# A change to a kernel

A Trainium2 kernel in raw Bass. Each change is traced through the code before it is run; then its result is given, and at the end why.

## The inputs

From the reference program:

~~~python
kernel_name = 'mk_recurrent_d1_jaxref_r8_1110f9'
~~~

The reference program's inputs, by name, type and shape:

~~~text
L0_attn_hidden_states: float32 [4, 512, 256]
L0_attn_qkv_w: float32 [3072, 256]
L0_attn_g_w: float32 [2048, 256]
L0_attn_b_w: float32 [16, 256]
L0_attn_gk_w: float32 [16, 256]
L0_attn_conv_w: float32 [3072, 4]
L0_attn_out_norm_w: float32 [128]
L0_attn_o_w: float32 [256, 2048]
L0_ffn_w1: float32 [704, 256]
L0_ffn_w2: float32 [704, 256]
L0_ffn_w3: float32 [256, 704]
~~~

## The kernel

This version passes the check below. Parts that the changes do not touch are left out, as marked.

~~~python
from contextlib import ExitStack
import concourse.bass as bass
from concourse import mybir
F32 = mybir.dt.float32
BF16 = mybir.dt.bfloat16
I32 = mybir.dt.int32
ALU = mybir.AluOpType
ACT = mybir.ActivationFunctionType
AX = mybir.AxisListType
P = 128
NB = 4
HG = 4
NC = 4
SEQ = NC * P
NG = 4
NI = NB * NG
D = 256
KD = D // P
F = 704
FM = 6
FR = F - (FM - 1) * P
NT = 2 * HG + 2
# ... lines 23 to 25 left out
C_ID, C_STR, C_ONES, C_EYE, C_NEG, C_EVEN, C_ODD = 0, 128, 256, 384, 640, 704, 705
C_ALL = 706
C_CAU, C_IND, C_THREE, C_TRI = C_ALL, C_ALL + P, C_ALL + P + HG * P, C_ALL + (2 + HG) * P
C_END = C_TRI + P
class Count:
    def __init__(self, sem, per, step=1, start=0):
        self.sem, self.per, self.step, self.start = sem, per, step, start
    def after(self, n, k):
        return (n * self.per + k) * self.step + self.start
def wait(eng, count, n, k):
    v = count.after(n, k)
    if not isinstance(v, int) or v > count.start:
        eng.wait_ge(count.sem, v)
# ... lines 39 to 61 left out
def ring():
    uses = []
    for stage in ORDER["pe"]:
        name, j, shift = parts_of(stage)
        if name in FREED:
            uses.append((stage, FREED[name][0], j if name == "QR" else j + 1, shift < 0))
        elif f"{name}{j}" in FREED:
            uses.append((f"{name}{j}", FREED[f"{name}{j}"][0], 1, False))
    return uses + [None] * (-len(uses) % BANKS)
# ... lines 71 to 83 stand in the diff
        body(2 * i + 1, 1)
        body(2 * i + 2, 0)
    body(NI - 1, 1)
    body(NI, 0)
RSQRT_STEPS = 3 + 3 * NEWTON
def rsqrt_steps(dve, sem, done, x, h, y, t):
    dve.wait_ge(sem, done)
    dve.tensor_scalar(h, x, -0.5, None, ALU.mult).then_inc(sem, 1)
    dve.tensor_scalar(y.bitcast(I32), x.bitcast(I32), 1, None, ALU.arith_shift_right).then_inc(sem, 1)
    dve.wait_ge(sem, done + 2)
    dve.tensor_scalar(y.bitcast(I32), y.bitcast(I32), -1.0, RSQRT_SEED, ALU.mult, ALU.add).then_inc(sem, 1)
    for i in range(NEWTON):
        dve.wait_ge(sem, done + 3 + 3 * i)
        dve.tensor_tensor(t, y, y, ALU.mult).then_inc(sem, 1)
        dve.wait_ge(sem, done + 4 + 3 * i)
        dve.tensor_tensor(t, t, h, ALU.mult).then_inc(sem, 1)
        dve.wait_ge(sem, done + 5 + 3 * i)
        dve.scalar_tensor_tensor(y, t, 1.5, y, ALU.add, ALU.mult).then_inc(sem, 1)
def attention_kernel(nc, x, wa, cw, bgk, wo, onw, w1t, w2t, w3t, cst, rows, diag, tri_d, out):
    ctx = ExitStack()
    with ctx:
        def sb(name, shape, dt=F32):
            return ctx.enter_context(nc.sbuf_tensor(name, shape, dt))
        def two(name, cols, dt=F32):
            return [sb(f"{name}{j}", [P, cols], dt) for j in range(2)]
        xnT = sb("xnT", [P, KD, NB * SEQ])
        acc = sb("acc", [P, NB * NC * D])
        cs = sb("cs", [P, C_ALL])
# ... lines 112 to 117 left out
        wv = sb("wv", [P, 1])
        KT, Kn, Vn = two("KT", SEQ), two("Kn", SEQ), two("Vn", SEQ)
        QT, SG, BP, PT = two("QT", 4 * SEQ), two("SG", 4 * SEQ), two("BP", 4 * SEQ), two("PT", 4 * SEQ)
        rk, eq2, so = two("rk", NC), two("eq2", 16), two("so", 16)
        wk, sR, dec = two("wk", 16), two("sR", 16), two("dec", 16)
        T, U = sb("T", [P, 4 * SEQ]), two("U", 4 * SEQ)
        OB = sb("OB", [P, 4 * SEQ])
# ... lines 125 to 131 stand in the diff
        gsb = VT
        Xf, X32, X64 = sb("Xf", [P, SEQ]), sb("X32", [P, SEQ]), sb("X64", [P, HG * 64])
        RY = sb("RY", [P, SEQ])
        S, o2 = sb("S", [P, SEQ]), sb("o2", [P, SEQ])
        Kh, OT = two("Kh", SEQ), two("OT", SEQ)
        blkB, blkU, blkt = sb("blkB", [P, 16, 16]), sb("blkU", [P, 16, 16]), sb("blkt", [P, 64])
        blkO = sb("blkO", [P, 16, 32])
        newton = [sqr[0][:, 16 * j:16 * j + 16] for j in range(4)]
        kx, fx, fo = sb("kx", [P, NC]), sb("fx", [P, 16]), sb("fo", [P, 16])
        nhalf = sb("nhalf", [P, 16])
        banks = [ctx.enter_context(nc.psum_tensor(f"bank{j}", [P, 512], F32)) for j in range(8)]
        bX, bZ, bO, bY, bS = banks[3:8]
        def sem(name):
            return ctx.enter_context(nc.semaphore(name))
# ... lines 146 to 154 left out
        X = [QT[t // 8][:, (t % 8) * D:(t % 8 + 1) * D] for t in range(16)]
# ... lines 156 to 163 left out
        with nc.Block() as block:
# ... lines 165 to 170 left out
            def _(sp):
                xv = x.rearrange("(n t p) d -> n p t d", p=P, n=2)
                for j in range(2):
                    sp.dma_start(QT[j][:, :].rearrange("p (t d) -> p t d", d=D), xv[j]).then_inc(s_x, 16)
                sp.dma_start(cs[:, :], cst[:, 0:C_ALL]).then_inc(s_c, 16)
                sp.dma_start(c0, cst[:, C_ALL:C_END]).then_inc(s_c, 16)
                sp.dma_start(bgs, bgk).then_inc(s_bg, 16)
                sp.dma_start(wv[:, :], onw).then_inc(s_bg, 16)
                for q in range(4):
                    sp.wait_ge(s_split, 5)
                    sp.dma_start(rows[q * P:(q + 1) * P], rowp[:, q]).then_inc(s_rows, 16)
                sp.wait_ge(s_rows, 64)
            @block.gpsimd
            def _(pool):
                for t in (Xf, X32, X64, HX, GX):
                    pool.memset(t[:], 0.0).then_inc(s_init, 1)
                pool.memset(acc[:, :], 0.0).then_inc(s_init, 1)
                for t in U:
                    pool.memset(t[:, :], 0.0).then_inc(s_init, 1)
                pool.memset(nhalf[:, :], -0.5).then_inc(s_init, 1)
                pool.wait_ge(s_c, 32)
                pool.wait_ge(s_init, 9)
                for c in range(NC):
                    pool.tensor_copy(GX[:, c, :], c0[:, C_IND - C_ALL:C_IND - C_ALL + 512]).then_inc(s_init, 1)
                    pool.tensor_copy(HX[:, c, :], c0[:, C_THREE - C_ALL:C_THREE - C_ALL + P]).then_inc(s_init, 1)
                pool.tensor_copy(cau[:, :], c0[:, C_CAU - C_ALL:C_CAU - C_ALL + P]).then_inc(s_init, 1)
                pool.tensor_copy(one3[:, :], c0[:, C_THREE - C_ALL:C_THREE - C_ALL + P]).then_inc(s_init, 1)
                pool.tensor_copy(idb[:, :], ident).then_inc(s_init, 1)
            @block.vector
            def _(dve):
                dve.wait_ge(s_x, 32)
                for t in range(16):
                    dve.bn_stats(bst[:, 6 * t:6 * t + 6], X[t]).then_inc(s_ln, 1)
# ... lines 204 to 211 left out
                for t in range(16):
                    if t == 0:
                        dve.wait_ge(s_ln, 33 + RSQRT_STEPS)
                    dve.tensor_scalar(X[t], X[t], mv[:, 2 * t:2 * t + 1], ty[:, t:t + 1],
                                      ALU.subtract, ALU.mult).then_inc(s_ln, 1)
                for q in range(8):
                    if q % 2:
                        dve.wait_ge(s_xt, q + 1)
                        dve.tensor_copy(xnT[:, q // 4, (q % 4) * 512:(q % 4 + 1) * 512], banks[q][:, :]).then_inc(s_xte, 1)
                dve.wait_ge(s_z, 1)
                dve.tensor_copy(zs, banks[0][:, :]).then_inc(s_zc, 1)
                dve.wait_ge(s_zc, 1)
                dve.tensor_scalar(na, zs, -1.0, None, ALU.mult).then_inc(s_zc, 1)
# ... lines 225 to 227 left out
                dve.scalar_tensor_tensor(spl, zs, 0.0, ez, ALU.min, ALU.subtract).then_inc(s_zc, 1)
                dve.wait_ge(s_zc, 3)
                sv = spl.rearrange("p (b c o) -> p b c o", b=NB, c=NC)
                for b in range(NB):
                    for dst, o, f in ((gl, 0, 1.0 / 16.0), (lb, 16, 1.0)):
                        dve.tensor_scalar(dst[:, b * 64:(b + 1) * 64].rearrange("p (g c h) -> p g c h", g=NG, c=NC),
                                          sv[:, b, :, o:o + 16].rearrange("p c (g h) -> p g c h", g=NG),
                                          f, None, ALU.mult).then_inc(s_g, 1)
                dve.wait_ge(s_eg, 2)
                dve.wait_ge(s_g, 8)
                dve.tensor_copy(Gs, banks[1][:, 0:256]).then_inc(s_g, 1)
                dve.tensor_tensor(Hs, lb, banks[1][:, 0:256], ALU.subtract).then_inc(s_g, 1)
                dve.wait_ge(s_g, 10)
                dve.tensor_tensor(Ws, Hs, banks[1][:, 256:512], ALU.add).then_inc(s_w, 1)
                dve.wait_ge(s_bg, 32)
                dve.tensor_scalar(wv[:, :], wv[:, :], 0.5, None, ALU.mult).then_inc(s_w, 1)
# ... lines 244 to 247 left out
                dve.tensor_copy(rp[0], banks[2][:, :].rearrange("p (q t) -> p q t", q=4)).then_inc(s_split, 1)
                dve.wait_ge(s_split, 1)
                dve.tensor_tensor(rf, banks[2][:, :].rearrange("p (q t) -> p q t", q=4), rp[0], ALU.subtract).then_inc(s_split, 1)
# ... lines 251 to 253 left out
                dve.tensor_tensor(rr, rf, rp[1], ALU.subtract).then_inc(s_split, 1)
# ... lines 255 to 257 left out
            def _(act):
                for q in range(0, 8, 2):
                    act.wait_ge(s_xt, q + 1)
                    act.copy(xnT[:, q // 4, (q % 4) * 512:(q % 4 + 1) * 512], banks[q][:, :]).then_inc(s_xte, 1)
                act.wait_ge(s_abs, 1)
                act.activation(ez, na, ACT.Exp).then_inc(s_exp, 1)
                act.wait_ge(s_exp, 1)
                act.activation(ez, ez, ACT.Ln, bias=1.0).then_inc(s_log, 1)
                act.wait_ge(s_cum, 1)
                act.activation(eG[:, :], banks[1][:, 0:256], ACT.Exp).then_inc(s_eg, 1)
                act.activation(eGC[:, :], banks[1][:, 256:512], ACT.Exp).then_inc(s_eg, 1)
                act.wait_ge(s_w, 1)
                act.activation(wK[:, :], Ws, ACT.Exp).then_inc(s_eg, 1)
                act.wait_ge(s_eg, 1)
                act.mul(eG[:, :], eG[:, :], -1.0).then_inc(s_eg, 1)
            @block.tensor
            def _(pe):
                pe.wait_ge(s_c, 32)
                for q in range(8):
                    kk, tq = q // 4, q % 4
                    pe.wait_ge(s_ln, 33 + RSQRT_STEPS + 4 * tq + 4)
                    for j in range(4):
                        mm = pe.transpose(banks[q][:, j * P:(j + 1) * P], X[4 * tq + j][:, kk * P:(kk + 1) * P], ident)
                    mm.then_inc(s_xt, 1)
                pe.wait_ge(s_bg, 32)
                pe.wait_ge(s_xte, 8)
                for t in range(16):
                    for kk in range(KD):
                        mm = pe.matmul(banks[0][:, 32 * t:32 * t + 32], xnT[:, kk, t * P:(t + 1) * P], bgs[:, kk, :],
                                       start=(kk == 0), stop=(kk == KD - 1))
                mm.then_inc(s_z, 1)
                pe.wait_ge(s_g, 8)
                pe.matmul(banks[1][:, 0:256], c0[:, C_TRI - C_ALL:C_TRI - C_ALL + P], gl, start=True, stop=True)
                pe.matmul(banks[1][:, 256:512], cs[:, C_ONES:C_ONES + P], gl, start=True, stop=True).then_inc(s_cum, 1)
                pe.wait_ge(s_g, 10)
# ... lines 293 to 298 stand in the diff
            gate=4, sub=32, x16=4, xm=4, z16=4, t16=4, u32=4, t32=4, x32=4, xe32=4, z32=4, u64=4, x64=4, xe64=4, z64=4, uf=4,
            ks=3, rr=3, y=4, ye=4, o=4, oe=4, su=3, s=3, kh=3, o2=4, sr=4, fx=1, nf=1, clr=3, fs=4, otp=4, ot=4,
            outp=4, acc=4).items()}
        C["outp"].start = C["clr"].start = 1
        for name, per in dict(wkv=1, wq=1, wg=1, cl=1, wol=1, rowl=6, dgw=8, dgr=1, tuw=1, ur=8).items():
# ... lines 304 to 306 left out
        def wait_bank(pe, name, n):
            j, m = RING_AT[name] - BANKS, n
            while True:
                if j < 0:
                    j, m = j + len(RING), m - 1
                    if isinstance(m, int) and m < 0:
                        return
                use = RING[j]
                here = use is not None
                if here and isinstance(m, int):
                    here = 2 <= m < NI + 2 if use[3] else m < NI
                if here:
                    wait(pe, C[use[1]], m - 2 if use[3] else m, use[2])
                    return
                j -= BANKS
        with nc.Block() as block:
            @block.tensor
            def _(pe):
                def project(n, p, t):
                    name = f"P{t}" if t < 6 else f"G{t - 6}"
                    if t in (0, 2, 6):
                        wait(pe, C[{0: "wkv", 2: "wq", 6: "wg"}[t]], n, 1)
                    wait_bank(pe, name, n)
                    for kk in range(KD):
                        mm = pe.matmul(bank(name)[:, :], wt[:, t if t < 6 else t - 4, kk, :], xnT[:, kk, bass.ds((n // NG) * SEQ, SEQ)],
                                       start=(kk == 0), stop=(kk == KD - 1))
                    mm.then_inc(C["proj"].sem, 1)
# ... lines 334 to 346 left out
                def rows_of(src, ready, k, name, done):
                    def go(n, p, _):
                        wait(pe, C[ready], n, k)
                        wait_bank(pe, name, n)
                        t = src[p] if isinstance(src, list) else src
                        for c in range(NC):
                            mm = pe.transpose(bank(name)[:, c * P:(c + 1) * P], t[:, c * P:(c + 1) * P], ident)
                        mm.then_inc(C[done].sem, 1)
# ... lines 355 to 370 left out
                def exponent(n, p, c):
                    wait(pe, C["rowl"], n, 6)
                    wait_bank(pe, f"E{c}", n)
# ... lines 374 to 376 left out
                def row_g(n, p, c):
                    wait_bank(pe, f"QR{c}", n)
                    pe.matmul(bank(f"QR{c}")[:, :], one3[:, :], GX[:, c, :], start=True, stop=True).then_inc(C["qrp"].sem, 1)
# ... lines 380 to 384 left out
                def out_t(n, p, c):
                    wait(pe, C["fs"], n, c + 1)
                    wait_bank(pe, f"OT{c}", n + 2)
# ... lines 388 to 391 left out
                def out_proj(n, p, c):
                    wait(pe, C["ot"], n, c + 1)
                    wait(pe, C["wol"], n, 1)
                    wait_bank(pe, f"OUT{c}", n + 2)
# ... lines 396 to 405 left out
                def la(n, p, c):
                    wait(pe, C["t16"], n, c + 1)
                    wait(pe, C["xe64"], n, c)
                    for h in range(HG):
                        mm = pe.matmul(pair(bX, h, 0), heads(BP[p], c)[:, h, :], half(T, c, 0, 16)[h], start=True, stop=True)
                    mm.then_inc(C["x16"].sem, 1)
# ... lines 412 to 417 stand in the diff
                def lc(n, p, c):
                    wait(pe, C["t32"], n, c + 1)
                    for h in range(HG):
                        mm = pe.matmul(pair(bX, h, 0), heads(BP[p], c)[:, h, :], half(T, c, 0, 32)[h], start=True, stop=True)
                    mm.then_inc(C["x32"].sem, 1)
                def ld(n, p, c):
# ... lines 424 to 439 left out
                def ra(n, p, c):
                    wait(pe, C["s"], n, c)
                    wait(pe, C["oe"], n, c)
                    pe.matmul(bO[:, :], KT[p][:, c * P:(c + 1) * P], S[:, :], start=True, stop=True).then_inc(C["ks"].sem, 1)
# ... lines 444 to 468 left out
                def rd(n, p, c):
                    wait(pe, C["kh"], n, c + 1)
# ... lines 471 to 478 left out
                bodies(pe, "pe", dict(
                    P=project, G=lambda n, p, t: project(n, p, t + 6), GR=gram, GT=gram_t,
                    TK=rows_of(KT, "silu", 1, "TK0", "tkp"), TV=rows_of(VT, "silu", 2, "TV0", "tvp"),
                    SK=stats_k, SQ=stats_q, E=exponent, QR=row_g, QK=qk, OT=out_t, OUT=out_proj,
                    La=la, Lb=lb_, Lc=lc, Ld=ld, Le=le, Lf=lf, Ra=ra, Rb=rb, Rc=rc, Rd=rd))
            @block.scalar
            def _(act):
                def conv_start(n, p, t):
                    if t == 0:
                        wait(act, C["cl"], n, 1)
                    wait(act, C["proj"], n, t + 1)
                    wait(act, C["silu"], n, t - 1)
                    act.copy(xr[t % 2][:, :], bank(f"P{t}")[:, :])
                    act.activation(cacc[t % 2][:, :], bank(f"P{t}")[:, :], ACT.Identity,
                                   scale=cwt[:, t, 3:4]).then_inc(C["raw"].sem, 1)
# ... lines 494 to 498 left out
                    act.activation(th[t % 2][:, :], cacc[t % 2][:, :], ACT.Tanh, scale=0.5).then_inc(C["th"].sem, 1)
# ... lines 500 to 505 left out
                    act.activation(th[h % 2][:, :], bank(f"G{h}")[:, :], ACT.Tanh, scale=0.5).then_inc(C["th"].sem, 1)
# ... lines 507 to 553 left out
                def square_q(n, p, c):
# ... lines 555 to 559 left out
                    act.activation(sqr[c % 2][:, :], QT[p][:, c * SEQ:(c + 1) * SEQ], ACT.Square).then_inc(C["sq"].sem, 1)
                def square_o(n, p, c):
                    wait(act, C["oe"], n, c + 1)
                    wait(act, C["sr"], n, c)
                    act.activation(o2[:, :], OB[:, c * SEQ:(c + 1) * SEQ], ACT.Square).then_inc(C["o2"].sem, 1)
# ... lines 565 to 570 left out
                bodies(act, "act", dict(
                    P=conv_start, H=silu_tanh, G=gate_tanh, GS=gram_scaled, TK=k_rows, TV=v_rows, E=decay,
                    SK=square_k, SQ=square_q, QR=row_decay, Lc=lc, Le=le, Lf=lf, Rb=rb, Rc=rc, Ro=square_o, FS=scale_out))
            @block.vector
            def _(dve):
                def tap(d):
                    def conv(n, p, t):
                        if d == 1:
                            wait(dve, C["raw"], n, t + 1)
# ... lines 580 to 582 left out
                        dve.scalar_tensor_tensor(a[:, d:SEQ], b[:, 0:SEQ - d], cwt[:, t, 3 - d:4 - d], a[:, d:SEQ],
                                                 ALU.mult, ALU.add).then_inc(C["conv"].sem, 1)
                    return conv
                def silu(n, p, t):
                    wait(dve, C["th"], n, t + 1)
                    if t == 0:
                        wait(dve, C["ks"], n - 2, 3)
                        dst = KT[p][:, :]
                    elif t == 1:
                        wait(dve, C["gtp"], n - 1, 1)
                        dst = VT[:, :]
                    else:
                        wait(dve, C["o"], n - 2, 4)
                        dst = QT[p][:, :].rearrange("p (c h t) -> p c h t", c=NC, h=HG)[:, :, t - 2, :]
# ... lines 597 to 599 left out
                    dve.scalar_tensor_tensor(dst, a, 1.0, b, ALU.add, ALU.mult).then_inc(C["silu"].sem, 1)
                def gate(n, p, h):
                    wait(dve, C["th"], n, 7 + h)
                    wait(dve, C["ot"], n - 2, 4)
                    dve.scalar_tensor_tensor(SG[p][:, h * SEQ:(h + 1) * SEQ], th[h % 2][:, :], 1.0, bank(f"G{h}")[:, :],
                                             ALU.add, ALU.mult).then_inc(C["gate"].sem, 1)
                def stats_k(n, p, _):
                    wait(dve, C["stat"], n, 1)
                    dve.tensor_scalar(kx[:, :], bank("SK0")[:, 0:NC], 4e-6, None, ALU.add).then_inc(C["nk"].sem, 1)
                def gram_cols(n, p, _):
# ... lines 610 to 615 left out
                    last.then_inc(C["gr"].sem, 1)
                def stats_q(n, p, _):
                    wait(dve, C["sqp"], n, 4)
                    dve.tensor_scalar(eq2[p][:, :], bank("SQ0")[:, 0:16], OUT_EPS * P, OUT_EPS * P * 4e-6,
                                      ALU.mult, ALU.add).then_inc(C["nq"].sem, 1)
                def weigh(n, p, c):
# ... lines 622 to 624 left out
                    dve.scalar_tensor_tensor(t, bank(f"QK{c}")[:, :], rk[p][:, c:c + 1], t,
                                             ALU.mult, ALU.mult).then_inc(C["pt"].sem, 1)
                def la(n, p, c):
                    wait(dve, C["x16"], n, c + 1)
                    neg = cs[:, C_NEG:C_NEG + 64].unsqueeze(1).to_broadcast([P, HG, 64])
                    dve.tensor_tensor(halves(Xf, 0, 0, 16).rearrange("p (h m) u -> p h m u", h=HG),
                                      bX[:, 0:256].rearrange("p (h m u) -> p h m u", h=HG, m=4),
                                      neg.rearrange("p h (m u) -> p h m u", m=4), ALU.mult).then_inc(C["xm"].sem, 1)
                def lt(n, p, c):
                    if c == 0:
                        wait(dve, C["ur"], n, 8)
                        wait(dve, C["clr"], n - 2, 3)
                    wait(dve, C["x64"], n - 1, c + 1)
# ... lines 638 to 643 stand in the diff
                    dve.transpose(T[:, c * SEQ:(c + 1) * SEQ], U[p][:, c * SEQ:(c + 1) * SEQ]).then_inc(C["t32"].sem, 1)
                def ld(n, p, c):
                    wait(dve, C["z32"], n, c + 1)
                    u = heads(U[p], c)
                    z = bZ[:, 0:256].rearrange("p (h m u) -> p h m u", h=HG, m=2)
                    dve.tensor_copy(u[0:32, :, 32:64], z[0:32, :, 0, :])
                    dve.transpose(heads(T, c)[32:64, :, 0:32], z[0:32, :, 0, :])
                    dve.tensor_copy(u[64:96, :, 96:128], z[64:96, :, 1, :]).then_inc(C["u64"].sem, 1)
                def ra(n, p, c):
                    wait(dve, C["ks"], n, c)
                    wait(dve, C["o"], n, c)
                    wait(dve, C["vn"], n, 1)
                    wait(dve, C["ks_"], n, 3)
                    for h in range(HG):
                        j = 4 * c + h
                        last = dve.scalar_tensor_tensor(RY[:, h * P:(h + 1) * P], bO[:, h * P:(h + 1) * P], sR[p][:, j:j + 1],
                                                        Vn[p][:, c * P:(c + 1) * P], ALU.mult, ALU.add)
                    last.then_inc(C["rr"].sem, 1)
                def rd(n, p, c):
                    wait(dve, C["su"], n, c + 1)
                    wait(dve, C["o"], n, c + 1)
                    if c == 0:
                        dve.tensor_copy(S[:, :], bS[:, :]).then_inc(C["s"].sem, 1)
                    else:
                        wait(dve, C["s"], n, c)
                        for h in range(HG):
                            j = 4 * c + h
                            s = S[:, h * P:(h + 1) * P]
                            last = dve.scalar_tensor_tensor(s, s, dec[p][:, j:j + 1], bS[:, h * P:(h + 1) * P],
                                                            ALU.mult, ALU.add)
                        last.then_inc(C["s"].sem, 1)
                def rs(n, p, c):
                    wait(dve, C["o2"], n, c + 1)
                    dve.tensor_reduce(so[p][:, 4 * c:4 * c + 4], heads(o2), AX.X, ALU.add).then_inc(C["sr"].sem, 1)
                def out_factor(n, p, _):
                    wait(dve, C["sr"], n, 4)
                    wait(dve, C["nq"], n, 1)
                    wait(dve, C["nf"], n - 1, 1)
                    dve.scalar_tensor_tensor(fx[:, :], so[p][:, :], 1.0 / P, eq2[p][:, :], ALU.mult, ALU.add).then_inc(C["fx"].sem, 1)
                def clear(n, p, _):
                    wait(dve, C["y"], n, 4)
                    u = U[p][:, :].rearrange("p (u t) -> p u t", t=P)
                    for b in range(3):
                        dve.memset(u[32 * b:32 * b + 32, :, 32 * b + 32:P], 0.0).then_inc(C["clr"].sem, 1)
                def gated(n, p, c):
                    wait(dve, C["otp"], n, c + 1)
                    wait(dve, C["outp"], n, max(c - 1, 0))
                    sg = SG[p][:, :].rearrange("p (h t) -> p h t", h=HG)[:, :, c * P:(c + 1) * P]
                    dve.scalar_tensor_tensor(heads(OT[c % 2]), bank(f"OT{c}")[:, :].rearrange("p (h t) -> p h t", h=HG),
                                             wv[:, 0:1], sg, ALU.mult, ALU.mult).then_inc(C["ot"].sem, 1)
                def add_out(n, p, c):
# ... lines 695 to 704 stand in the diff
                    wait(pool, C["e"], n, c + 1)
                    if c == 0:
                        wait(pool, C["gr"], n, 1)
                    g = gr[:, c * P:(c + 1) * P].unsqueeze(1).to_broadcast([P, HG, P])
                    pool.tensor_tensor(heads(BP[p], c), heads(PT[p], c), g, ALU.mult).then_inc(C["bp"].sem, 1)
                def q_decay(n, p, c):
# ... lines 711 to 714 left out
                    pool.tensor_tensor(q, q, gr[:, :], ALU.mult).then_inc(C["qt"].sem, 1)
                def invert_blocks(n, p, j):
# ... lines 717 to 722 left out
                    for s in range(15 - 5 * j, 10 - 5 * j, -1):
                        w = 16 - s
                        t = blkt[:, 0:s * w].rearrange("p (r t) -> p r t", r=s)
                        col = blkB[:, 0:s, s:s + 1].to_broadcast([P, s, w])
                        row = blkU[:, s:s + 1, s:16].to_broadcast([P, s, w])
                        wait(pool, sub, n, 1 + 2 * (w - 1))
                        pool.tensor_tensor(t, col, row, ALU.mult).then_inc(sub.sem, 1)
                        wait(pool, sub, n, 2 + 2 * (w - 1))
                        u = blkU[:, 0:s, s:16]
                        pool.tensor_tensor(u, u, t, ALU.subtract).then_inc(sub.sem, 1)
# ... lines 733 to 739 left out
                def norm_k(n, p, _):
# ... lines 741 to 743 left out
                    pool.tensor_tensor(rk[p][:, :], kx[:, :], nhalf[:, 0:NC], ALU.pow).then_inc(C["kn_"].sem, 1)
# ... lines 745 to 748 left out
                    pool.tensor_tensor(by(wk[p][:, :]), by(wK[:, g]), r, ALU.mult).then_inc(C["ks_"].sem, 1)
                    pool.tensor_tensor(by(sR[p][:, :]), by(eG[:, g]), r, ALU.mult).then_inc(C["ks_"].sem, 1)
                    pool.tensor_copy(dec[p][:, :], eGC[:, g]).then_inc(C["ks_"].sem, 1)
                def norm_o(n, p, _):
                    wait(pool, C["fx"], n, 1)
                    wait(pool, C["fs"], n - 1, 4)
                    pool.tensor_tensor(fo[:, :], fx[:, :], nhalf[:, :], ALU.pow).then_inc(C["nf"].sem, 1)
                def k_scaled(n, p, c):
                    wait(pool, C["ks_"], n, 3)
                    wait(pool, C["kn"], n, 1)
                    wait(pool, C["su"], n, c - 1 if c else 0)
                    k = Kn[p][:, c * P:(c + 1) * P].unsqueeze(1).to_broadcast([P, HG, P])
                    pool.tensor_tensor(heads(Kh[c % 2]), k, each(wk[p][:, 4 * c:4 * c + 4]), ALU.mult).then_inc(C["kh"].sem, 1)
                bodies(pool, "pool", dict(E=build_b, QR=q_decay, IV=invert_blocks, SK=norm_k, FN=norm_o, Rk=k_scaled))
            @block.sync
            def _(sp):
                def weights(n, name, lo, hi):
                    wait(sp, C["proj"], n - 1, 2 if lo == 0 else NT)
                    sp.dma_start(wt[:, lo:hi], wa[bass.ds(n % NG, 1), :, lo:hi].rearrange("a p t k o -> (a p) t k o")
                                 ).then_inc(C[name].sem, 16)
                def gate_weights(n):
                    wait(sp, C["proj"], n, 6)
                    sp.dma_start(wt[:, 2:6], wa[bass.ds(n % NG, 1), :, 6:NT].rearrange("a p t k o -> (a p) t k o")
                                 ).then_inc(C["wg"].sem, 16)
                def taps(n):
                    wait(sp, C["conv"], n - 1, 18)
                    sp.dma_start(cwt[:], cw[bass.ds(n % NG, 1)].rearrange("a p t i -> (a p) t i")).then_inc(C["cl"].sem, 16)
# ... lines 776 to 784 left out
                def out_weights(n):
                    wait(sp, C["outp"], n - 1, 4)
                    sp.dma_start(wot[:], wo[bass.ds(n % NG, 1)].rearrange("a p h d -> (a p) h d")).then_inc(C["wol"].sem, 16)
                def blocks_out(n, p):
                    wait(sp, C["bp"], n, 4)
                    for b in range(8):
                        src = BP[p][16 * b:16 * b + 16, :].rearrange("p (u t) -> p u t", t=P)[:, :, 16 * b:16 * b + 16]
                        dst = diag.rearrange("(u b) r t -> b r u t", b=8)[b]
                        sp.dma_start(dst, src).then_inc(C["dgw"].sem, 16)
# ... lines 794 to 801 left out
                def place_inverses(n, p):
                    wait(sp, C["y"], n - 2, 4)
                    wait(sp, C["t32"], n - 2, 4)
                    for b in range(8):
                        lo = 32 * (b // 2)
                        dst = U[p][16 * b:16 * b + 16, :].rearrange("p (u t) -> p u t", t=P)[:, :, lo:lo + 32]
                        src = tri_d.rearrange("(u b) r t -> b r u t", b=8)[b]
                        sp.dma_start(dst, src).then_inc(C["ur"].sem, 16)
# ... lines 810 to 823 left out
                out_weights(0)
                body(-1, 1)
                body(0, 0)
                with sp.Fori(0, (NI - 2) // 2) as i:
                    body(2 * i + 1, 1)
# ... lines 829 to 860 stand in the diff
                        sp.wait_ge(f_fin, t + 1 if c == 0 else t)
                        sp.dma_start(xin[c % 2], x[bass.ds(t * P, P), :]).then_inc(f_xin, 16)
                        sp.wait_ge(f_fin, t + 2)
                        sp.dma_start(out[bass.ds(t * P, P), :], fin[c % 2]).then_inc(f_st, 16)
                sp.wait_ge(f_st, 16 * NB * NC + 16)
            @block.vector
# ... lines 867 to 910 stand in the diff
                        dve.wait_ge(f_dn, b * NC + 1)
                        dve.scalar_tensor_tensor(hid[m], th[m % 2][:, :], 1.0, banks[2 + m % 2][:, :],
                                                 ALU.add, ALU.mult).then_inc(f_hid, 1)
                    for c in range(NC):
                        t = b * NC + c
                        dve.wait_ge(f_tg, t + 1)
                        dve.scalar_tensor_tensor(ug[c % 2], tg[c % 2], 1.0, banks[4 + c % 2][:, 0:D], ALU.add, ALU.mult).then_inc(f_ug, 1)
                        dve.wait_ge(f_ug, 2 * t + 2)
                        dve.scalar_tensor_tensor(ug[c % 2], ug[c % 2], 0.25, acc[:, bass.ds(t * D, D)], ALU.mult, ALU.mult).then_inc(f_ug, 1)
# ... lines 920 to 922 left out
                        dve.tensor_tensor(fin[c % 2], ug[c % 2], xin[c % 2], ALU.add).then_inc(f_fin, 1)
            @block.scalar
            def _(act):
                with act.Fori(0, NB) as b:
                    for m in range(FM):
                        act.wait_ge(f_up, b * FM + m + 1)
                        act.wait_ge(f_hid, b * FM + (m or 1))
                        act.activation(th[m % 2][:, :], banks[m % 2][:, :], ACT.Tanh, scale=0.5).then_inc(f_th, 1)
                    for c in range(NC):
                        t = b * NC + c
                        act.wait_ge(f_dn, t + 2)
                        act.wait_ge(f_ug, 2 * t - 1 if c > 0 else 2 * t + 1)
                        act.activation(tg[c % 2], banks[4 + c % 2][:, 0:D], ACT.Tanh, scale=0.25).then_inc(f_tg, 1)
# ... lines 936 to 949 stand in the diff
                            o = banks[2 * w + m % 2][:, :]
                            for kk in range(KD):
                                for a in range(3):
                                    mm = pe.matmul(o, w12[w][:, kk, m * P:(m + 1) * P], parts[a][:, kk, at],
                                                   start=(kk == 0 and a == 0), stop=(kk == KD - 1 and a == 2))
                        mm.then_inc(f_up, 1)
                    for c in range(NC):
                        t = b * NC + c
                        if c == 0:
                            pe.wait_ge(f_hid, b * FM + FM + 1)
                            pe.wait_ge(f_ug, 2 * t + 1)
# ... lines 961 to 967 stand in the diff
    import numpy as np
    p, t = np.arange(P)[:, None], np.arange(P)[None, :]
    c = np.zeros((P, C_END), np.float32)
# ... lines 971 to 984 left out
def kernel(**inputs):
# ... lines 986 to 1009 left out
    args["diag"] = nc.dram_tensor("diag", (P, 16, 16), F32, kind="Internal").ap()
    args["tri_d"] = nc.dram_tensor("tri_d", (P, 16, 32), F32, kind="Internal").ap()
# ... lines 1012 to 1015 left out
~~~

## The check

Each version is built for the chip and then run in the instruction-level simulator with its race detector on. The run must end, and the outputs must be finite and agree with the reference within bounds. A version can fail by a data race, a semaphore race, a deadlock, NaN or inf, wrong values, a read of memory that it has not written, or a refusal by the build. The simulator fills memory that was never written with NaN and refuses most reads of bytes that still belong to an earlier tile.

## Change 1, to the kernel above

~~~diff
--- before.py
+++ after.py
@@ -71,13 +71,15 @@
 RING = ring()
 RING_AT = {u[0]: j for j, u in enumerate(RING) if u}
 assert not any(u[3] for u in RING[-BANKS:] if u)
-def bodies(eng, name_, stages):
+def bodies(eng, name_, stages, after={}):
     def body(k, parity):
         for stage in ORDER[name_]:
             name, j, shift = parts_of(stage)
             n = k + shift
             if not (isinstance(n, int) and not 0 <= n < NI):
                 stages[name](n, (parity + shift) % 2, j)
+            elif n == NI and stage in after:
+                after[stage]()
     body(-1, 1)
     body(0, 0)
     with eng.Fori(0, (NI - 2) // 2) as i:
@@ -125,7 +127,9 @@
         wt = sb("wt", [P, 6, KD, P])
         wot = sb("wot", [P, HG, D])
         cwt = sb("cwt", [P, 6, 4])
-        xr, cacc, th = two("xr", SEQ), two("cacc", SEQ), two("th", SEQ)
+        taps4 = sb("taps4", [P, 4 * SEQ])
+        xr, cacc = ([taps4[:, (2 * a + j) * SEQ:(2 * a + j + 1) * SEQ] for j in range(2)] for a in range(2))
+        th = two("th", SEQ)
         sqr = two("sqr", SEQ)
         VT = sb("VT", [P, SEQ])
         gr = sb("gr", [P, SEQ])
@@ -293,6 +297,13 @@
                 for q, src in enumerate((Gs, Gs, Hs, Hs)):
                     mm = pe.transpose(banks[2][:, q * P:(q + 1) * P], src[:, (q % 2) * P:(q % 2 + 1) * P], ident)
                 mm.then_inc(s_rt, 1)
+        FP = FM * P
+        raw = [U[0][:, 0:KD * F], wt[:].rearrange("p t k o -> p (t k o)")[:, 0:KD * F]]
+        w3 = [t[:, j * D:(j + 1) * D] for t in (KT[0], Kn[0], Vn[0]) for j in range(2)]
+        w12 = [SG[0][:, j * KD * FP // 2:(j + 1) * KD * FP // 2].bitcast(BF16).rearrange("p (k f) -> p k f", k=KD) for j in range(2)]
+        parts = [t[:, :].bitcast(BF16).rearrange("p (k t) -> p k t", k=KD) for t in (QT[0], BP[0], PT[0])]
+        sums, thr, nthr = sqr[0][:, 0:6], sqr[0][:, 16:19], sqr[0][:, 32:35]
+        f_w, f_sum, f_q, f_lo = (sem(x) for x in ("ffn_w_loaded", "abs_sums", "ternary_steps", "split_low"))
         C = {name: Count(sem(name), per) for name, per in dict(
             proj=NT, raw=6, conv=18, th=6 + HG, silu=6, sq=5, stat=1, sqp=4, nk=1, kn_=1, ks_=3, nq=1,
             tkp=1, kn=1, tvp=1, vn=1, grp=1, gh=1, gtp=1, gr=1, ep=4, e=4, bp=4, qkp=4, pt=4, qrp=3, eq=3, qt=3,
@@ -412,6 +423,12 @@
                 def lb_(n, p, c):
                     wait(pe, C["xm"], n, c + 1)
                     wait(pe, C["uf"], n, c)
+                    if isinstance(n, int) and n == NI - 1 and c == NC - 1:
+                        pe.wait_ge(f_sum, 7)
+                        ones = cs[:, C_ONES:C_ONES + P]
+                        pe.matmul(bZ[:, 256:258], ones, sums[:, 0:2], start=True, stop=True)
+                        for j in range(2, 6):
+                            pe.matmul(bZ[:, 258:259], ones, sums[:, j:j + 1], start=(j == 2), stop=(j == 5))
                     for h in range(HG):
                         mm = pe.matmul(pair(bZ, h, 0), heads(Xf)[:, h, :], half(U[p], c, 1, 16)[h], start=True, stop=True)
                     mm.then_inc(C["z16"].sem, 1)
@@ -638,6 +655,9 @@
                     dve.transpose(T[:, c * SEQ:(c + 1) * SEQ], U[p][:, c * SEQ:(c + 1) * SEQ]).then_inc(C["t16"].sem, 1)
                 def lb_(n, p, c):
                     wait(dve, C["z16"], n, c + 1)
+                    if isinstance(n, int) and n == NI - 1 and c == NC - 1:
+                        dve.tensor_scalar(thr, bZ[:, 256:259], 0.5 / (F * D), 0.5e-8, ALU.mult, ALU.add).then_inc(f_q, 1)
+                        dve.tensor_scalar(nthr, bZ[:, 256:259], -0.5 / (F * D), -0.5e-8, ALU.mult, ALU.add).then_inc(f_q, 1)
                     dve.tensor_tensor(halves(U[p], c, 1, 16), bZ[:, 0:256].rearrange("p (g u) -> p g u", u=16),
                                       halves(U[p], c, 1, 16), ALU.add).then_inc(C["u32"].sem, 1)
                     wait(dve, C["u32"], n, c + 1)
@@ -695,10 +715,62 @@
                     wait(dve, C["outp"], n, c + 1)
                     a = acc[:, bass.ds((n // NG) * (NC * D) + c * D, D)]
                     dve.tensor_tensor(a, bank(f"OUT{c}")[:, 0:D], a, ALU.add).then_inc(C["acc"].sem, 1)
+                def abs_sums(*js):
+                    def go():
+                        if js[0] == 0:
+                            dve.memset(sums, 0.0).then_inc(f_sum, 1)
+                            dve.wait_ge(f_w, 16 * (2 + FM))
+                            dve.wait_ge(f_sum, 1)
+                        for j in js:
+                            src = raw[j] if j < 2 else (KT[0], Kn[0])[j - 2][:, :] if j < 4 else w3[4]
+                            dve.tensor_reduce(sums[:, j:j + 1], src, AX.X, ALU.add, apply_absolute_value=True).then_inc(f_sum, 1)
+                        if js[-1] == 4:
+                            dve.tensor_reduce(sums[0:FR, 5:6], w3[5][0:FR], AX.X, ALU.add, apply_absolute_value=True).then_inc(f_sum, 1)
+                    return go
+                def ternary(j):
+                    def go():
+                        if j < 2:
+                            todo = [(w12[j][:, :, 0:F], raw[j].rearrange("p (k f) -> p k f", k=KD),
+                                     taps4[:, 0:KD * F].rearrange("p (k f) -> p k f", k=KD), P)]
+                        else:
+                            todo = [(t[0:r, 0:w], t[0:r, 0:w], taps4[0:r, i * SEQ:i * SEQ + w], r) for i, (t, r, w) in enumerate(
+                                ((KT[0], P, SEQ), (Kn[0], P, SEQ), (Vn[0], P, D)))]
+                            todo.append((w3[5][0:FR], w3[5][0:FR], taps4[0:FR, 3 * SEQ:3 * SEQ + D], FR))
+                            dve.memset(w3[5][FR:P], 0.0).then_inc(f_q, 1)
+                        done = 2 + 2 * j + (j == 2)
+                        dve.wait_ge(f_q, done)
+                        for i, (dst, src, low, r) in enumerate(todo):
+                            dve.tensor_scalar(low, src, nthr[0:r, j:j + 1], None, ALU.is_lt).then_inc(f_q, 1)
+                            dve.wait_ge(f_q, done + 1 + 2 * i)
+                            dve.scalar_tensor_tensor(dst, src, thr[0:r, j:j + 1], low, ALU.is_gt, ALU.subtract).then_inc(f_q, 1)
+                    return go
+                def pads():
+                    for w in w12:
+                        dve.memset(w[:, :, F:FP], 0.0)
+                def split(q, j):
+                    b, kk = q // KD, q % KD
+                    def go():
+                        if q == 0 and j == 0:
+                            wait(dve, C["o"], NI - 2, 4)
+                            wait(dve, C["proj"], NI - 1, NT)
+                        r, part = (t[:, kk, b * SEQ:(b + 1) * SEQ] for t in (xnT, parts[j]))
+                        if j:
+                            dve.wait_ge(f_lo, 5 * q + 2 * j)
+                        dve.tensor_copy(part, r).then_inc(f_lo, 1)
+                        if j < 2:
+                            dve.wait_ge(f_lo, 5 * q + 2 * j + 1)
+                            dve.tensor_tensor(r, r, part, ALU.subtract).then_inc(f_lo, 1)
+                    return go
+                ffn = {"C" + "abc"[j] + str(q + 1): split(q, j) for q in range(5) for j in range(3)}
+                ffn.update(H2=abs_sums(0), H3=abs_sums(1), H4=abs_sums(2, 3), H5=abs_sums(4),
+                           G1=ternary(0), SQ3=ternary(1), QK0=ternary(2), QK1=pads)
                 dve.sem_inc(C["clr"].sem, 1)
                 bodies(dve, "dve", dict(
                     Ca=tap(1), Cb=tap(2), Cc=tap(3), H=silu, G=gate, SK=stats_k, GT=gram_cols, SQ=stats_q, QK=weigh,
-                    Lt=lt, La=la, Lb=lb_, Ld=ld, Ra=ra, Rd=rd, Rs=rs, FN=out_factor, CL=clear, OT=gated, OUT=add_out))
+                    Lt=lt, La=la, Lb=lb_, Ld=ld, Ra=ra, Rd=rd, Rs=rs, FN=out_factor, CL=clear, OT=gated, OUT=add_out), after=ffn)
+                for q in (5, 6, 7):
+                    for j in range(3):
+                        split(q, j)()
             @block.gpsimd
             def _(pool):
                 def build_b(n, p, c):
@@ -829,32 +901,29 @@
                     out_weights(2 * i + 1)
                     body(2 * i + 2, 0)
                     out_weights(2 * i + 2)
-                out_weights(NI - 1)
                 for name, m in (("wkv", 1), ("wq", 1), ("cl", 1), ("rowl", 6)):
                     wait(sp, C[name], NI, m)
-        FP = FM * P
-        raw = [QT[0][:, 0:KD * F], QT[1][:, 0:KD * F], PT[0][:, 0:5 * D], PT[0][0:FR, 5 * D:6 * D]]
-        w12 = [t[:, 0:KD * FP // 2].bitcast(BF16).rearrange("p (k f) -> p k f", k=KD) for t in (PT[1], SG[0])]
-        lowt = BP[0][:, 0:KD * F]
-        q3 = BP[1][:, 0:6 * D].rearrange("p (m d) -> p m d", m=6)
-        parts = [t[:, :].bitcast(BF16).rearrange("p (k t) -> p k t", k=KD) for t in (T, U[0], OB)]
-        hid = [QT[m // 3][:, (m % 3) * SEQ:(m % 3 + 1) * SEQ] for m in range(6)]
-        xin = [Kn[j][:, 0:D] for j in range(2)]
-        fin = [Vn[j][:, 0:D] for j in range(2)]
+                wait(sp, C["o"], NI - 2, 4)
+                wait(sp, C["y"], NI - 2, 4)
+                wait(sp, C["t32"], NI - 2, 4)
+                wait(sp, C["kh"], NI - 2, 3)
+                wait(sp, C["proj"], NI - 1, NT)
+                sp.dma_start(raw[0].rearrange("p (k f) -> p k f", k=KD), w1t.rearrange("(k p) f -> p k f", k=KD)).then_inc(f_w, 16)
+                sp.dma_start(raw[1].rearrange("p (k f) -> p k f", k=KD), w2t.rearrange("(k p) f -> p k f", k=KD)).then_inc(f_w, 16)
+                for m in range(FM):
+                    r = FR if m == FM - 1 else P
+                    sp.dma_start(w3[m][0:r], w3t[m * P:m * P + r]).then_inc(f_w, 16)
+                out_weights(NI - 1)
+        hid = [t[:, j * SEQ:(j + 1) * SEQ] for t in (QT[1], PT[1]) for j in range(3)]
+        xin, fin = (VT[:, 0:D], VT[:, D:2 * D]), (gr[:, 0:D], gr[:, D:2 * D])
         tg = [Kh[j][:, 0:D] for j in range(2)]
         ug = [OT[j][:, 0:D] for j in range(2)]
-        sums, thr, nthr = newton[0][:, 0:4], newton[1][:, 0:4], newton[2][:, 0:4]
         with nc.Block() as block:
-            f_w, f_sum, f_tot, f_q, f_lo = (sem(x) for x in ("ffn_w_loaded", "abs_sums", "abs_totals", "ternary_steps", "split_low"))
             f_up, f_th, f_hid, f_dn, f_tg = (sem(x) for x in ("up_ready", "up_tanh", "hidden_ready", "down_ready", "down_tanh"))
             f_ug, f_xin, f_fin, f_st = (sem(x) for x in ("gated_steps", "x_reloaded", "final_ready", "stored"))
             @block.sync
             def _(sp):
                 sp.sem_inc(f_st, 16)
-                sp.dma_start(raw[0].rearrange("p (k f) -> p k f", k=KD), w1t.rearrange("(k p) f -> p k f", k=KD)).then_inc(f_w, 16)
-                sp.dma_start(raw[1].rearrange("p (k f) -> p k f", k=KD), w2t.rearrange("(k p) f -> p k f", k=KD)).then_inc(f_w, 16)
-                sp.dma_start(raw[2].rearrange("p (m d) -> p m d", m=5), w3t[0:5 * P].rearrange("(m p) d -> p m d", m=5)).then_inc(f_w, 16)
-                sp.dma_start(raw[3], w3t[5 * P:F]).then_inc(f_w, 16)
                 with sp.Fori(0, NB) as b:
                     for c in range(NC):
                         t = b * NC + c
@@ -867,44 +936,6 @@
             def _(dve):
                 for x1 in (f_hid, f_ug, f_fin):
                     dve.sem_inc(x1, 1)
-                dve.wait_ge(f_w, 64)
-                dve.memset(sums, 0.0).then_inc(f_sum, 1)
-                dve.wait_ge(f_sum, 1)
-                for j in range(4):
-                    r = FR if j == 3 else P
-                    dve.tensor_reduce(sums[0:r, j:j + 1], raw[j], AX.X, ALU.add, apply_absolute_value=True).then_inc(f_sum, 1)
-                dve.wait_ge(f_tot, 1)
-                half_mean = 0.5 / (F * D)
-                dve.tensor_scalar(thr[:, 0:3], banks[0][:, 0:3], half_mean, 0.5e-8, ALU.mult, ALU.add).then_inc(f_q, 1)
-                dve.tensor_scalar(nthr[:, 0:3], banks[0][:, 0:3], -half_mean, -0.5e-8, ALU.mult, ALU.add).then_inc(f_q, 1)
-                dve.wait_ge(f_q, 2)
-                for j, (dst, rows_, src) in enumerate((
-                        (w12[0][:, :, 0:F], P, raw[0]), (w12[1][:, :, 0:F], P, raw[1]), (q3[:, 0:5], P, raw[2]), (q3[0:FR, 5], FR, raw[3]))):
-                    col = min(j, 2)
-                    low = lowt[0:rows_, 0:src.shape[1]]
-                    if j:
-                        dve.wait_ge(f_q, 2 + 2 * j)
-                    dve.tensor_scalar(low, src, nthr[0:rows_, col:col + 1], None, ALU.is_lt).then_inc(f_q, 1)
-                    dve.wait_ge(f_q, 3 + 2 * j)
-                    if j < 2:
-                        dst, src, low = (dst, *(v.rearrange("p (k f) -> p k f", k=KD) for v in (src, low)))
-                    elif j == 2:
-                        src, low = (v.rearrange("p (m d) -> p m d", m=5) for v in (src, low))
-                    dve.scalar_tensor_tensor(dst, src, thr[0:rows_, col:col + 1], low, ALU.is_gt, ALU.subtract).then_inc(f_q, 1)
-                for z in (w12[0][:, :, F:FP], w12[1][:, :, F:FP], q3[FR:P, 5]):
-                    dve.memset(z, 0.0).then_inc(f_q, 1)
-                def split(b):
-                    at = bass.ds(b * SEQ, SEQ)
-                    r = xnT[:, :, at]
-                    for j in range(3):
-                        if j:
-                            dve.wait_ge(f_lo, b * 5 + 2 * j)
-                        dve.tensor_copy(parts[j][:, :, at], r).then_inc(f_lo, 1)
-                        if j < 2:
-                            dve.wait_ge(f_lo, b * 5 + 2 * j + 1)
-                            dve.tensor_tensor(r, r, parts[j][:, :, at], ALU.subtract).then_inc(f_lo, 1)
-                for b in range(NB):
-                    split(b)
                 with dve.Fori(0, NB) as b:
                     for m in range(FM):
                         dve.wait_ge(f_th, b * FM + m + 1)
@@ -936,14 +967,9 @@
             @block.tensor
             def _(pe):
                 pe.sem_inc(f_dn, 1)
-                pe.wait_ge(f_sum, 5)
-                pe.matmul(banks[0][:, 0:2], cs[:, C_ONES:C_ONES + P], sums[:, 0:2], start=True, stop=True)
-                pe.matmul(banks[0][:, 2:3], cs[:, C_ONES:C_ONES + P], sums[:, 2:3], start=True, stop=False)
-                pe.matmul(banks[0][:, 2:3], cs[:, C_ONES:C_ONES + P], sums[:, 3:4], start=False, stop=True).then_inc(f_tot, 1)
-                pe.wait_ge(f_q, 13)
-                pe.wait_ge(f_lo, 5 * NB)
                 with pe.Fori(0, NB) as b:
                     at = bass.ds(b * SEQ, SEQ)
+                    pe.wait_ge(f_lo, 10 * b + 10)
                     for m in range(FM):
                         pe.wait_ge(f_hid, b * FM + (m or 1))
                         for w in range(2):
@@ -961,7 +987,7 @@
                         else:
                             pe.wait_ge(f_ug, 2 * t - 1)
                         for m in range(FM):
-                            mm = pe.matmul(banks[4 + c % 2][:, 0:D], hid[m][:, c * P:(c + 1) * P], q3[:, m, :],
+                            mm = pe.matmul(banks[4 + c % 2][:, 0:D], hid[m][:, c * P:(c + 1) * P], w3[m],
                                            start=(m == 0), stop=(m == FM - 1))
                         mm.then_inc(f_dn, 1)
 def constants():
~~~

### Trace

1. Hunks, in order.
- `bodies` gains `after`, called when a stage's `n == NI`.
- `xr` and `cacc` become views of `taps4` (2048 columns).
- New views: `raw` on `U[0]` and `wt`, `w3` on `KT[0]`, `Kn[0]`, `Vn[0]`, `w12` on `SG[0]`, `parts` on `QT[0]`, `BP[0]`, `PT[0]`, and `sums`/`thr`/`nthr` on `sqr[0]`. Four `f_` semaphores move earlier.
- PE `lb_` adds five matmuls into `bZ[:, 256:259]`; DVE `lb_` adds two threshold ops.
- DVE gains `abs_sums`, `ternary`, `pads` and `split` as fillers.
- Sync gets five waits, eight weight loads, and a later `out_weights(NI-1)`.
- The final block loses that work, remaps `hid`, `xin`, `fin`, and has PE wait on `f_lo`.

2. When do the fillers run? `wait_bank` maps a ring round m to `m - 2` for a negative shift and to m otherwise. This fits projection-side stages at shift +1 and output stages at shift -1. `n == NI` then falls in `body(NI - 1, 1)`, beside the recurrence of n=15 (p=1) and the outputs of n=14 (p=0). The `ORDER` lists are left out.

3. Load and sum counts. Sync issues 2 + 6 DMAs, so `f_w` ends at 128, and `dve.wait_ge(f_w, 16 * (2 + FM))` asks for 128. `f_sum`: memset 1, H2 gives 2, H3 gives 3, H4 gives 5, H5 gives 7. PE's `pe.wait_ge(f_sum, 7)` matches. Column 5 is zeroed first and reduced only on rows 0:64 (FR = 704 - 640 = 64), so no unwritten row of `w3[5]` is summed.

4. PSUM of the thresholds. Column 258 opens with `start=(j == 2)` and closes at j=5 before the later `start=True` matmuls. The Trainium skill's PSUM page says that flag clears bits over the bank, not data, so 256:258 keep their values. DVE reads after `wait(dve, C["z16"], n, c + 1)`, and PE's matmuls complete in program order. The reads precede `u32` on DVE's FIFO, so later work that follows `u32` is behind them. This closes.

5. Ternary counts. `lb_` leaves `f_q` at 2. j=0: wait 2, low 3, wait 3, result 4. j=1: 4, 5, 6. j=2: memset 7, `done = 7`, then pairs 8/9, 10/11, 12/13, 14/15 with waits 8, 10, 12, 14. The `low` slices differ for j=2; j=1 reuses `taps4` only after `f_q` reaches 4. No count is off.

6. Could `w12` overwrite `SG[0]` while `gated(14)` needs it? The ordinary `gate` has `wait(dve, C["ot"], n - 2, 4)`, and DVE itself produces `ot`. All OT stages must therefore precede `G0` in its queue, and `ternary(0)` sits at `G1`; `ternary(1)` at `SQ3` and `pads` at `QK1` rest on the left-out order. `w12` takes 2 × 768 = 1536 of 2048 columns. No clash seen.

7. `sqr[0]`: `stats_q(15)` waits `sqp` for n=15, so PE has finished reading the squares before the filler memset in the next body. `taps4`: silu of n=15 waits `th`, and its own reads are complete before the squares of `QT[1]`, which stand behind the `sqp` wait of `stats_q(15)`. Both are covered.

8. Split. Each q adds 5 to `f_lo`: copy 5q+1, subtract 5q+2, copy 5q+3, subtract 5q+4, copy 5q+5. Its waits are 5q+1, 5q+2, 5q+3, 5q+4. That needs Ca, Cb, Cc of one index in turn, in the unprinted order. `xnT` is edited only after `proj` (15, 10); `QT[0]` and `PT[0]` after `o` (14, 4). Eight q give 40, and PE's `10 * b + 10` ends at 40. The removed `f_q` wait of 13 is replaced by the end of the preceding block.

9. Sync's loads, buffer by buffer. `wt`: the loads up to index NI are awaited, then `proj` (15, 10). `Kn[0]`: `kh` (14, 3). `KT[0]` and `Vn[0]`: `o` and `y` of n=14 are late in the chain. `U[0]`: `y` and `t32` of n=14 cover PE's last product and DVE's transpose.

10. Is there another access to `U[0]`? `clear(14)` has p=0. It executes `wait(dve, C["y"], n, 4)` and then three memsets on `u[32 * b:32 * b + 32, :, 32 * b + 32:P]`. `raw[0]` is `U[0][:, 0:1408]`, eleven 128-column groups, so it includes columns 32..127 of every group on partitions 0..31. The two writes overlap.

11. Does `place_inverses` show that `y` and `t32` suffice? It writes only columns `lo:lo + 32`, the diagonal blocks that `clear` leaves alone. The new load writes whole rows, so the precedent does not carry over. `clr` is awaited only by DVE's `lt`; no printed sync wait names it.

12. Does another wait imply `clear`? `y` (14, 4) is exactly what releases it, so sync and DVE can proceed side by side. `o` (14, 4) comes from PE after the Y evacuation; no printed line makes it wait for DVE work behind `clear`. `kh` is Pool's, and `t32` precedes `y`. `proj` (15, 10) and the row loads for index 16 may pass through bank releases made by DVE. Whether those releases sit behind CL depends on the omitted order and sync lines.

13. Consequence if unordered: the DMA and the memset write the same bytes, and a late memset could erase weights before `abs_sums(0)`. The `f_w` wait orders DVE's reads after the load, but says nothing about an earlier-queued memset against that load.

14. Final block: `hid` uses six slices of `QT[1]` and `PT[1]`, `xin`/`fin` use `VT` and `gr`, and `w3` is fp32 as `q3` was. `out_weights(15)` waits `outp` (14, 4) after the `f_w` loads are issued, so fillers and outputs do not block each other through it.

15. Weighing: counts, thresholds and the remaining aliases hold. The riskiest access is the load into `U[0]`, overlapping `clear(14)` with no wait on `clr`. Only an indirect order in unprinted lines could save it. A data race is the likelier forecast, with a pass close behind.

Verdict before the run: it fails with a data race (chance of passing: 46 in 100).

### Result

The version failed with a data race.

~~~text
RaceCondition: Single-core race (core 0)
WRITE(U0) without proper synchronization with prior op WRITE(U0) that updates ffn_w_loaded to 16, but this WRITE only waited on ffn_w_loaded >= 0. The prior op is SDMA packets on HWDGE queue of SP (qSPDynamicHW) engines 0,1,2,3,4,5,6,7,8,9,10,11,12,13,14,15 (#482 on engine 0).
Prior Instruction I-5324 :  SP DMACopy wait:S[proj]>=160 out=[dt.float32@U0_set:[[2048, 128], [704, 2], [1, 704]]] in=[dt.float32@in_w1t_set:[[704, 128], [90112, 2], [1, 704]]] queue=qSPDynamicHW mode=Copy oob_is_err=True cce_op=AluOpType.bypass single_packet=False ant_dge_precooked=True  update:S[ffn_w_loaded]+=16
Current Instruction I-4024 : DVE Memset wait:S[y]>=60 out=[dt.float32@U0_set+32:[[2048, 32], [128, 16], [1, 96]]] mode=Const constant=0  update:S[clr]++1
~~~

## Trying a fix

Step 10 found this fault: I-4024 is a memset of `clear(14)`, whose `y` wait is 14 * 4 + 4 = 60, and I-5324 loads `raw[0]` into `U0` after `proj` 160. Sync must also await all three `clr` increments of index 14.

~~~diff
--- before.py
+++ after.py
@@ -907,4 +907,5 @@
                 wait(sp, C["y"], NI - 2, 4)
                 wait(sp, C["t32"], NI - 2, 4)
+                wait(sp, C["clr"], NI - 2, 3)
                 wait(sp, C["kh"], NI - 2, 3)
                 wait(sp, C["proj"], NI - 1, NT)
~~~

The new wait asks for 14 * 3 + 3 + 1 = 46, the count after the third memset of `clear(14)`; later `clr` increments follow on the same engine. The message shows `ffn_w_loaded >= 0` at the memset, so no filler wait stands before it in the DVE queue and a deadlock is unlikely. The remaining risk is a second race or a misplaced filler in the left-out order, hidden so far by this one. Chance of passing: 77 in 100.

The patched version deadlocked.

~~~text
DeadlockException: Deadlock detected!
simulate(): machine quiescent with 34 timeline(s) still parked — deadlock:
  core 0 I-1986: parked on DeviceAcquire { device: Engine { engine: PE, component: WAIT_STAGE }, role: OTHER, parts: DeviceParts { mask: 65535, mode: 0 } }
  core 0 I-1986: parked on SemWait { wait: SyncWait { sync_type: semaphore, id: 158, ant_name: Some("t32"), wait_mode: sem_ge_imm, wait_value: Some(64), wait_reg: None }, receive_overhead_ns: 29 }
  core 0 I-1987: parked on DeviceAcquire { device: Engine { engine: PE, component: WAIT_STAGE }, role: OTHER, parts: DeviceParts { mask: 65535, mode: 0 } }
  core 0 I-1988: parked on DeviceAcquire { device: Engine { engine: PE, component: WAIT_STAGE }, role: OTHER, parts: DeviceParts { mask: 65535, mode: 0 } }
[cut]
~~~

### A second try, on top of the first

The first cause stands: the race is gone, and a deadlock that it likely hid now shows. The message is cut after PE. PE is parked on `t32` 64, which is 15 * 4 + 4, the wait of `lc(15, 3)`. That stage follows PE's `lb_(15, 3)`, so `f_sum` has likely reached 7, and the loads and sums are done. What is missing is DVE's `lb_(15, 3)`, which also supplies the first two `f_q` increments. The change puts `ternary(0)` at `G1`, where DVE waits for `f_q` 2. If one of the ternary stages precedes `Lb3` in the left-out order, DVE waits for its own later work; this is likely the fault. A repair must place all ternary steps behind `lb_(15, 3)`, since `SQ3` and `QK0` continue the same count. The place after `bodies` is certain without the unprinted order.

~~~diff
--- before.py
+++ after.py
@@ -763,10 +763,12 @@
                     return go
                 ffn = {"C" + "abc"[j] + str(q + 1): split(q, j) for q in range(5) for j in range(3)}
-                ffn.update(H2=abs_sums(0), H3=abs_sums(1), H4=abs_sums(2, 3), H5=abs_sums(4),
-                           G1=ternary(0), SQ3=ternary(1), QK0=ternary(2), QK1=pads)
+                ffn.update(H2=abs_sums(0), H3=abs_sums(1), H4=abs_sums(2, 3), H5=abs_sums(4))
                 dve.sem_inc(C["clr"].sem, 1)
                 bodies(dve, "dve", dict(
                     Ca=tap(1), Cb=tap(2), Cc=tap(3), H=silu, G=gate, SK=stats_k, GT=gram_cols, SQ=stats_q, QK=weigh,
                     Lt=lt, La=la, Lb=lb_, Ld=ld, Ra=ra, Rd=rd, Rs=rs, FN=out_factor, CL=clear, OT=gated, OUT=add_out), after=ffn)
+                for j in range(3):
+                    ternary(j)()
+                pads()
                 for q in (5, 6, 7):
                     for j in range(3):
~~~

After `bodies`, `lb_(15, 3)` has raised `f_q` to 2, and `ternary` runs through 4, 6 and 15 with no wait on later work. All readers of `SG[0]` stand earlier in the same queue and are complete by `add_out`'s waits for `outp`, which PE raises after `ot`, and the block still ends before the final one reads the weights. The loads, sums and first splits stay in the pipeline. The main risk is that DVE hangs elsewhere, at a `split` whose `f_lo` count assumes another stage order, since the message does not show DVE. Chance of passing: 66 in 100.

The patched version passed the check.

The pass confirms that awaiting `clr` 46 ends the race and that moving the ternary steps ends the deadlock; a chip has not run it. Only their `f_q` waits moved, since `pads` waits for nothing, so those waits held DVE. Which ternary stage precedes `Lb3` remains a guess at `ORDER`. The patch cures both faults and gives up the overlap of `ternary` and `pads` with the recurrence. Any place behind `lb_(15, 3)` would meet the `f_q` wait, so the place after `bodies` is later than the rule asks. Moving `pads` was not tested alone. The first try drew too much from `ffn_w_loaded >= 0`: it shows only that no `f_w` wait stands before the memset, and says nothing of waits on `f_q` or `f_lo`, or of a filler queued after the memset.

## Why change 1 failed

The rule that decides the race: two writes of the same bytes need an order between them, and a shared wait on `y` gives none. The check's race detector enforces it, and the code supplies the overlap of eleven column groups. Before the change, `place_inverses` wrote only diagonal blocks of `U[p]`, which `clear` leaves alone, and `lt` awaited `clr` of n-2 before the next use. The later load into `U[0]` had neither protection. DVE's `f_w` wait in `abs_sums(0)` orders its reads, not this memset.

The second fault has its own rule: an engine's queue must not wait for a count that only a later entry of that same queue raises. The ternary steps need the two `f_q` increments of DVE's `lb_(15, 3)`. Before the change both stood in straight-line order in the final block.

A chip would be at risk from the race too: the Trainium skill's architecture page calls unsynced concurrent access to the same memory a real hazard, and a late memset would zero loaded w1 weights. That is not run.

The trace in hindsight. Step 10 found the race, and step 11 that `place_inverses` gives no precedent. The recounts agree: 60, 160, eleven groups, `f_q` ending at 15, `f_lo` at 40. The first result settles step 12's open doubt: no indirect order through `proj` or the bank releases protects the load. Steps 2, 6, 8 and 12 leaned on the left-out `ORDER`; step 8 left the sequence of `Ca`, `Cb`, `Cc` open, and the pass bears it out. Step 5 counted `f_q` rightly, but the trace did not ask whether the fillers' waits stand after `lb_` in DVE's queue. The deadlock and the pass of the patched version show that at least one did not. Step 15's weighing, that the counts and the remaining aliases hold, left that question out.

To carry over. When a dead buffer is reused for a new DMA load, list every reader and writer of it, housekeeping clears included, and check that the load is ordered after each. A wait that releases both the clear and the load does not order them. When work is slotted into an engine's queue, check also that what it waits for is not raised later in that same queue, nor by another engine that itself waits for a later entry of it: right counts do not show this.
